# A change to a kernel

A Trainium2 kernel in raw Bass. Each change is traced through the code before it is run; then its result is given, and at the end why.

## The inputs

The reference program's inputs, by name, type and shape:

~~~text
x: float32 [6250, 256]
src: int32 [100000]
dst: int32 [100000]
edge_attr_65: float32 [100000, 65]
edge_weight: float32 [100000]
L0_gnn_W_e1: float32 [256, 64]
L0_gnn_b_e1: float32 [256]
L0_gnn_W_e2: float32 [256, 256]
L0_gnn_b_e2: float32 [256]
L0_gnn_W_le: float32 [256, 256]
L0_gnn_b_le: float32 [256]
L0_gnn_W_g1: float32 [256, 256]
L0_gnn_b_g1: float32 [256]
L0_gnn_ln_g: float32 [256]
L0_gnn_ln_b: float32 [256]
L0_gnn_W_g2: float32 [256, 256]
L0_gnn_b_g2: float32 [256]
L1_gnn_Wc: float32 [256, 240]
L1_gnn_Wp: float32 [64, 16]
L1_gnn_attn_src: float32 [1, 4, 64]
L1_gnn_attn_dst: float32 [1, 4, 64]
L1_gnn_pos_attn_src: float32 [1, 4, 16]
L1_gnn_pos_attn_dst: float32 [1, 4, 16]
L1_gnn_att_comb: float32 [4, 2]
L2_gnn_Wl1: float32 [256, 256]
L2_gnn_bl1: float32 [256]
L2_gnn_Wr1: float32 [256, 256]
L2_gnn_Wl2: float32 [256, 256]
L2_gnn_bl2: float32 [256]
L2_gnn_Wr2: float32 [256, 256]
L2_gnn_Wl3: float32 [256, 256]
L2_gnn_bl3: float32 [256]
L2_gnn_Wr3: float32 [256, 256]
L3_gnn_W_rel: float32 [256, 256]
L3_gnn_b_rel: float32 [256]
L3_gnn_W_root: float32 [256, 256]
L3_gnn_gamma: float32 [256]
L3_gnn_beta: float32 [256]
~~~

## The kernel

This version passes the check below. Parts that the changes do not touch are left out, as marked.

~~~python
import concourse.bass as bass
from concourse import mybir
from contextlib import ExitStack, contextmanager
FP32 = mybir.dt.float32
I32 = mybir.dt.int32
BF16 = mybir.dt.bfloat16
PARTS = 3
ALU = mybir.AluOpType
ACT = mybir.ActivationFunctionType
AX = mybir.AxisListType
P = 128
D = 256
KH = D // P
GE = 512
TI = GE // P
W = 40
H = 4
DH = D // H
RING = 6
# ... lines 20 to 23 left out
def pipelined(eng, count, unroll, stages):
    lags = max(lag for lag, _ in stages)
    ahead = max(0, -min(lag for lag, _ in stages))
    def step(turn, u):
        for lag, f in stages:
            t = turn * unroll + u - lag
            if isinstance(t, int) and not 0 <= t < count:
                continue
            f(t, (u - lag) % unroll, turn + (u - lag) // unroll)
    head = -(-(lags + unroll) // unroll)
    loops = max(0, (count - 1 - ahead) // unroll - head)
    if loops < 2:
        head, loops = 0, 0
    for s in range(-ahead, head * unroll):
        step(s // unroll, s % unroll)
    if loops:
        with eng.Fori(0, loops) as it:
            for u in range(unroll):
                step(it + head, u)
    for s in range((head + loops) * unroll, count + lags):
        step(s // unroll, s % unroll)
def came(s, v, ring, unroll, each):
    return (v * (unroll // ring) + s // ring + 1) * each
# ... lines 47 to 51 left out
def later(t, n):
    return not isinstance(t, int) or t >= n
def gnn_kernel(nc, ins, out, depth):
    N = ins["x"].shape[0]
    E = ins["src"].shape[0]
    NG = -(-E // GE)
    TAILP = (E - GE * (NG - 1)) // TI
    NT = -(-N // P)
    LASTR = N - P * (NT - 1)
    NW = N + W + P
# ... lines 62 to 64 left out
    def rows(t):
        return LASTR if isinstance(t, int) and t == NT - 1 else P
    ctx = ExitStack()
    taken = []
    def sems(tag, names):
        got = [nc.alloc_semaphore(f"{tag}_{n}") for n in names.split()]
        taken.extend(got)
        return got
# ... lines 73 to 77 left out
    def scoped(scope, tag):
        def sb(name, shape, dt=FP32):
            return scope.enter_context(nc.sbuf_tensor(f"{tag}_{name}", shape, dt))
        def ps(name, shape):
            free = 1
            for n in shape[1:]:
                free *= n
            whole = scope.enter_context(nc.psum_tensor(f"{tag}_{name}", [P, -(-free // 512) * 512], FP32))
            flat = whole[0:shape[0], 0:free]
            if len(shape) == 3:
                return flat.rearrange("p (a b) -> p a b", b=shape[2])
            return flat
        return sb, ps
    def dram(name, shape, dt=FP32):
        return nc.dram_tensor(name, shape, dt, kind="Internal").ap()
    with ctx:
        sb, _ = scoped(ctx, "all")
# ... lines 95 to 104 left out
        agg = sb("agg", [P, KH, NW])
# ... lines 106 to 117 left out
        epsc = sb("epsc", [P, 1])
        idx = [sb(f"idx{s}", [P, TI], I32) for s in range(RING)]
        invdeg = sb("invdeg", [P, NT])
        wT = {}
        for n in "Wl1 Wr1 Wl2 Wr2 Wl3 Wr3 W_rel W_root".split():
            wT[n] = sb("T" + n, [P, KH, D])
        rows_of = {}
        for n in "bl1 bl2 bl3".split():
            rows_of[n] = sb("R" + n, [P, D])
# ... lines 127 to 132 left out
        sb, _ = scoped(layer0, "l0")
        for n in "W_g1 W_g2 fuse".split():
            wT[n] = sb("T" + n, [P, KH, D])
        wT["attn"] = sb("Tattn", [P, KH, D + 2 * H])
        w_e1T = sb("w_e1T", [65, D])
        for n in "b_le c2 b_g1 b_g2".split():
            rows_of[n] = sb("R" + n, [P, D])
        def extra_lo(eng, g):
            return eng.value_load(ctrl[0:1, bass.ds(g + c_extra, 1)], min_val=0, max_val=NG * NKW)
        def extra_hi(eng, g):
            return eng.value_load(ctrl[0:1, bass.ds(g + c_extra + 1, 1)], min_val=0, max_val=NG * NKW)
        far = [False]
# ... lines 145 to 156 left out
        def edge_tables():
            with ExitStack() as scope:
                sb, ps = scoped(scope, "et")
                blocks = [(a, min(P, NG - a)) for a in range(0, NG, P)]
                NB = len(blocks)
# ... lines 162 to 169 left out
                last = sb("last", [P, NB])
# ... lines 171 to 180 left out
                ps_b = ps("ps_b", [P, NG])
# ... lines 182 to 444 left out
                        nc.vector.tensor_copy(wT["attn"][:, :, D:D + 2 * H], ps_vt[:, :, :]).then_inc(v, 1)
# ... lines 446 to 544 left out
        def edge_phase(tag, kind, table, width):
            mlp, attn = kind == "mlp", kind == "attn"
            with ExitStack() as scope:
# ... lines 548 to 556 left out
                if mlp:
# ... lines 558 to 562 left out
                    ps_a = ps("ps_a", [65, GE])
                    ps_h = ps("ps_h", [P, KH, GE])
                    ps_e = ps("ps_e", [P, TI, D])
                if attn:
                    dstb = [sb(f"dstb{i}", [W, GE], I32) for i in range(RING)]
                    bound = [sb(f"bound{i}", [H, GE + 1]) for i in range(RING)]
                    dwin = [sb(f"dwin{i}", [W, PARTS * H], BF16) for i in range(RING)]
                    dwinx = sb("dwinx", [W, PARTS * H], BF16)
                    ohT = [sb(f"ohT{i}", [W, GE], BF16) for i in range(2)]
                    ohTx = sb("ohTx", [W, GE], BF16)
                    nbx = sb("nbx", [W, 1])
                    dsum = sb("dsum", [P, TI, H])
                    esc = [sb(f"esc{i}", [P, TI, H]) for i in range(3)]
                    leaky = [sb(f"leaky{i}", [P, TI, H]) for i in range(3)]
                    bel = [sb(f"bel{i}", [P, TI, H]) for i in range(2)]
# ... lines 578 to 585 left out
                    ps_d = ps("ps_d", [P, TI, PARTS * H])
# ... lines 587 to 606 left out
                with nc.Block() as block:
# ... lines 608 to 661 left out
                    def _(dve):
# ... lines 663 to 764 left out
                        def attn_expand(g, s, v):
# ... lines 766 to 773 left out
                            lo, hi = extra_lo(dve, g), extra_hi(dve, g)
                            with between(dve, lo, hi) as q:
                                k = q - lo + 1
                                dve.wait_ge(xd, q + 1)
                                nc.vector.tensor_tensor(
                                    nbx[:, :], nbase[:, bass.ds(g, 1)],
                                    starts[0:W, bass.ds(bounded(dve, k, MAXX - 1), 1)],
                                    ALU.add).then_inc(xnb, 1)
                                dve.wait_ge(xnb, q + 1)
                                nc.vector.tensor_scalar(ohTx[:, :], dstb[s][:, :], nbx[:, :], None,
                                                        ALU.is_equal).then_inc(xohT, 1)
                        def attn_leaky(g, s, v):
                            if far[0]:
                                hi = extra_hi(dve, g)
                                dve.wait_ge(xd, hi + 1)
                            dve.wait_ge(expanded, g + 1)
                            nc.vector.tensor_reduce(dsum[:, :, :],
                                                    ps_d[:, :, :].rearrange("p i (c h) -> p i h c", h=H), AX.X,
                                                    ALU.add).then_inc(dadded, 1)
                            dve.wait_ge(gathered[s], came(s, v, RING, RING, 64))
                            dve.wait_ge(dadded, g + 1)
                            nc.vector.tensor_tensor(esc[s % 3][:, :, :], dsum[:, :, :], G[s][:, :, D:D + H],
                                                    ALU.add).then_inc(added, 1)
# ... lines 797 to 825 left out
                        def attn_message(g, s, v):
# ... lines 827 to 832 left out
                            nc.vector.tensor_tensor(
                                msg[b][:, 0:n, :].rearrange("p i (h d) -> p i h d", h=H),
                                G[s][:, 0:n, 0:D].rearrange("p i (h d) -> p i h d", h=H),
                                eeo[b][:, 0:n, 0:H].unsqueeze(3).broadcast_to([P, n, H, DH]), ALU.mult).then_inc(messaged, 1)
                        nc.vector.memset(xrel[:, :], 0.0).then_inc(xmerged, 1)
                        if attn:
                            nc.vector.memset(nbx[:, :], 0.0).then_inc(xd, 1)
                            nc.vector.memset(eeo[0][:, :, H:H + 1], 1.0)
                            nc.vector.memset(eeo[1][:, :, H:H + 1], 1.0)
                            nc.vector.memset(floor[:, :], -BIG)
                            nc.vector.memset(ownhalf[:, 0:1], 0.0)
                            for i in range(RING):
                                m = nc.vector.memset(bound[i][:, GE:GE + 1], BIG)
                            m.then_inc(onesset, 1)
                            for k in range(KH):
                                hm = headmask[:, k * P:(k + 1) * P:DH]
                                m = nc.vector.tensor_reduce(ownhalf[:, 1 + k:2 + k], hm, AX.X, ALU.add)
                            m.then_inc(onesset, 1)
                            dve.wait_ge(onesset, 2)
                            nc.vector.tensor_scalar(ownhalf[:, 1:], ownhalf[:, 1:], BIG, -BIG, ALU.mult,
# ... lines 853 to 859 stand in the diff
                                      (2, attn_scan), (5, merge), (3, window), (3, attn_message),
                                      (1 - RING, index)]
                        else:
                            stages = [(1 - RING, index), (0, window), (0, further), (1, merge)]
                        either(dve, lambda: pipelined(dve, NG, RING, stages))
                        dve.wait_ge(merged, NG * (2 if attn else 1))
                    @block.tensor
                    def _(pe):
                        def segment_sum(o, m, w, slot_ee):
                            for k in range(KH):
                                for i in range(TI):
                                    last = nc.tensor.matmul(o[:, k, :], m[:, i, k * P:(k + 1) * P], w[:, i, :],
# ... lines 872 to 913 left out
                        def mlp_embed(g, s, v):
                            b = s % 2
                            pe.wait_ge(relued, (g + 1) * KH)
                            if later(g, 1):
                                pe.wait_ge(biased, g)
                            for i in range(TI):
                                for k in range(KH):
                                    m = nc.tensor.matmul(ps_e[:, i, :], hid[b][:, k, i * P:(i + 1) * P],
                                                         wT["fuse"][:, k, :], start=(k == 0), stop=(k == KH - 1))
                            m.then_inc(embedded, 1)
                        def dst_scores(w, o, start):
                            wv, m = o.rearrange("n (p i) -> n i p", i=TI), None
                            for i in range(TI):
                                m = nc.tensor.matmul(ps_d[:, i, :], wv[:, i, :], w, start=start, stop=True)
                            return m
                        def attn_score(g, s, v):
                            b = s % 2
                            if far[0]:
                                lo, hi = extra_lo(pe, g), extra_hi(pe, g)
                            pe.wait_ge(windowed, g + 1)
                            if later(g, 1):
                                pe.wait_ge(dadded, g)
                            pe.nop(nofuse=True)
                            dst_scores(dwin[s][:, :], ohT[b], True).then_inc(expanded, 1)
                            if not far[0]:
                                return
                            with between(pe, lo, hi) as q:
                                pe.wait_ge(xohT, q + 1)
                                pe.wait_ge(xwin, q * 16 + 16)
                                pe.nop(nofuse=True)
                                dst_scores(dwinx[:, :], ohTx, False).then_inc(xd, 1)
                        def attn_turn(g, s, v):
                            b = s % 2
                            pe.wait_ge(leaked, g + 1)
                            if later(g, 2):
                                pe.wait_ge(ran, g - 1)
                            pe.nop(nofuse=True)
# ... lines 951 to 975 left out
                    def _(act):
                        if mlp:
# ... lines 978 to 983 left out
                            def relu_hidden(g, s, v):
# ... lines 985 to 987 left out
                                for k in range(KH):
                                    act.wait_ge(hidden, g * KH + k + 1)
                                    nc.scalar.activation(hid[b][:, k, :], ps_h[:, k, :], ACT.Relu,
                                                         bias=cols_of["b_e1"][:, k:k + 1]).then_inc(relued, 1)
# ... lines 992 to 996 left out
                        if attn:
                            def rescale(g, s, v):
                                act.wait_ge(shifted, g + 1)
# ... lines 1000 to 1014 stand in the diff
                                        m = nc.scalar.activation(msg[b][:, i, h * DH:(h + 1) * DH],
                                                                 G[s][:, i, h * DH:(h + 1) * DH], ACT.Copy,
# ... lines 1017 to 1023 stand in the diff
            weight = wT["W_g1"] if mlp else None
            if anysage:
                weight = wT[{"n2": "Wl1", "n3": "Wl2", "n4": "Wl3"}[tag]]
# ... lines 1027 to 1030 left out
            B = 4
            with ExitStack() as scope:
# ... lines 1033 to 1042 left out
                stats = [sb(f"stats{i}", [P, 6]) for i in range(B)]
                mv = [sb(f"mv{i}", [P, 2]) for i in range(B)]
                sd = [sb(f"sd{i}", [P, 1]) for i in range(B)]
                rstd = [sb(f"rstd{i}", [P, 1]) for i in range(B)]
                dst_ = sb("dst_", [H + 1, P])
                dtile = [sb(f"dtile{i}", [P, H + 1]) for i in range(2)]
                rden = [sb(f"rden{i}", [P, H]) for i in range(2)]
                mlpT = [sb(f"mlpT{i}", [P, KH, P]) for i in range(2)]
# ... lines 1051 to 1083 stand in the diff
                                sp.dma_start(rs[s][0:r, :], resid[bass.ds(t * P, r), :]).then_inc(loaded[s], 16)
                        def store(t, s, v):
                            r = rows(t)
                            sp.wait_ge(finished, t + 1)
# ... lines 1088 to 1091 left out
                            elif not last:
                                sp.wait_ge(outed, t + 1)
                                sp.dma_start(second[bass.ds(t * P, r), :], outt[s][0:r, :]).then_inc(stored[s], 16)
                        if mlp:
# ... lines 1096 to 1102 stand in the diff
                                         dparts[:, 0:NT - 1, :]).then_inc(sdone, 16)
                            sp.dma_start(t_dst[(NT - 1) * P:N, :], dparts[0:LASTR, NT - 1, :]).then_inc(sdone, 16)
# ... lines 1105 to 1110 left out
                    def _(act):
                        def stage(t, s, v):
# ... lines 1113 to 1117 left out
                            if attn:
                                if later(t, 1):
                                    act.wait_ge(dturned, t)
                                nc.scalar.activation(dst_[:, 0:r], den[:, bass.ds(t * P, r)],
# ... lines 1122 to 1139 stand in the diff
                                                         scale=cols_of["ln_g"][:, k:k + 1])
                            m.then_inc(midmoved, 1)
                        def move(t, s, v):
# ... lines 1143 to 1147 left out
                        def out_(t, s, v):
# ... lines 1149 to 1157 left out
                            if mlp:
                                nc.scalar.activation(dall[0:r, bass.ds(t, 1), :],
                                                     ps_n[s % 2][0:r, HCW:HCW + H].unsqueeze(1), ACT.Copy)
# ... lines 1161 to 1173 stand in the diff
                    def _(dve):
                        def norm(t, s, src, dest, base, nroot):
                            r = rows(t)
                            nc.vector.bn_stats(stats[s][0:r, :], src[0:r, :]).then_inc(c, 1)
# ... lines 1178 to 1184 stand in the diff
                                                           rstd[s][0:r, :], ALU.subtract, ALU.mult)
                        def fin_free(t, s, v):
                            if later(t, B):
                                dve.wait_ge(stored[s], v * 16 * ST)
                        def front(t, s, v):
# ... lines 1190 to 1202 stand in the diff
                                nc.vector.tensor_scalar(dtile[b][0:r, H:H + 1], ps_d[0:r, H:H + 1], 1.0, None,
                                                        ALU.max).then_inc(c, 1)
                                dve.wait_ge(c, CH * t + 1)
# ... lines 1206 to 1221 left out
                            else:
# ... lines 1223 to 1227 left out
                                dve.wait_ge(c, CH * t + 1)
                                nc.vector.tensor_scalar(u[s][0:r, :], y[s][0:r, :], 0.0, -1.0, ALU.max,
# ... lines 1230 to 1279 stand in the diff
                            if later(t, B):
                                dve.wait_ge(stored[s], v * 16 * ST)
                            nc.vector.tensor_tensor(outt[s][0:r, :], ps_n[s % 2][0:r, 0:D], rows_of[nbias][0:r, :],
                                                    ALU.add).then_inc(outed, 1)
# ... lines 1284 to 1290 stand in the diff
                                nc.vector.tensor_copy(part, dall[:, :, :]).then_inc(split, 1)
                                dve.wait_ge(split, 2 * k + 1)
                                nc.vector.tensor_tensor(dall[:, :, :], dall[:, :, :], part,
# ... lines 1294 to 1300 stand in the diff
                    def _(pe):
                        def product(o, lhs, w, r, width, sem):
                            for k in range(KH):
                                m = nc.tensor.matmul(o[0:r, 0:width], lhs[:, k, 0:r], w[:, k, 0:width],
                                                     start=(k == 0), stop=(k == KH - 1))
                            m.then_inc(sem, 1)
                        def sum_(t, s, v):
                            r = rows(t)
# ... lines 1309 to 1315 stand in the diff
                                    pe.wait_ge(c, CH * t)
                                pe.nop(nofuse=True)
                                nc.tensor.transpose(ps_d[0:r, :], dst_[:, 0:r], ident[0:H + 1, 0:H + 1]
                                                    ).then_inc(dturned, 1)
                                for k in range(KH):
                                    m = nc.tensor.transpose(ps_a[b][0:r, k * P:(k + 1) * P], st[s][:, k, 0:r],
                                                            ident[:, :])
# ... lines 1323 to 1338 stand in the diff
                            if later(t, 2):
                                pe.wait_ge(moved, t - 1)
                            for k in range(KH):
# ... lines 1342 to 1347 stand in the diff
                            if last:
                                for a in range(KH):
# ... lines 1350 to 1352 left out
                                                             start=(k == 0), stop=(k == KH - 1))
                                m.then_inc(nexted, 1)
# ... lines 1355 to 1363 stand in the diff
                @block.vector
                def _(dve):
                    nc.vector.memset(agg[:, 0, :], 0.0).then_inc(done, 1)
                    dve.wait_ge(done, 2)
# ... lines 1368 to 1370 left out
        def last_phase(tag):
            CW = 512
            NC_ = -(-N // CW)
            with ExitStack() as scope:
# ... lines 1375 to 1427 left out
                B = 4
# ... lines 1429 to 1468 left out
                        def root1(t, s, v):
                            r = rows(t)
                            act.wait_ge(c, t * 5 + 4)
                            nc.scalar.activation(sd2[s][0:r, :], mv2[s][0:r, 1:2], ACT.Sqrt,
                                                 bias=epsc[0:r, :]).then_inc(root, 1)
# ... lines 1474 to 1561 left out
~~~

## The check

Each version is built for the chip and then run in the instruction-level simulator with its race detector on. The run must end, and the outputs must be finite and agree with the reference within bounds. A version can fail by a data race, a semaphore race, a deadlock, NaN or inf, wrong values, a read of memory that it has not written, or a refusal by the build. The simulator fills memory that was never written with NaN and refuses most reads of bytes that still belong to an earlier tile.

## Change 1, to the kernel above

~~~diff
--- before.py
+++ after.py
@@ -853,7 +853,7 @@
                                                     ALU.add).then_inc(onesset, 1)
                             dve.wait_ge(onesset, 3)
                         if mlp:
-                            stages = [(1 - RING, index), (0, mlp_gate), (4, further), (4, merge), (1, window),
+                            stages = [(1 - RING, index), (0, mlp_gate), (3, further), (4, merge), (1, window),
                                       (1, mlp_message)]
                         elif attn:
                             stages = [(3, attn_below), (5, further), (0, attn_expand), (1, attn_leaky),
@@ -1000,15 +1000,17 @@
                                 if later(g, RING):
                                     act.wait_ge(merged, (g - RING + 1) * 2)
                                 nc.scalar.activation(resc[s][:, :], shift[:, :], ACT.Exp).then_inc(rescaled, 1)
-                            def message(g, s, v):
+                            def expo(g, s, v):
                                 b = s % 2
                                 act.wait_ge(belowed, g + 1)
-                                act.wait_ge(gathered[s], came(s, v, RING, RING, 64))
                                 if later(g, 2):
                                     act.wait_ge(summed, g - 1)
                                 nc.scalar.activation(eeo[b][:, :, 0:H], bel[b][:, :, :], ACT.Exp).then_inc(eemade, 1)
                                 nc.scalar.activation(rescf[s][:, :], ps_top[b][:, TI * H:TI * H + KH],
                                                      ACT.Copy).then_inc(eemade, 1)
+                            def message(g, s, v):
+                                b = s % 2
+                                act.wait_ge(gathered[s], came(s, v, RING, RING, 64))
                                 act.wait_ge(eemade, g * 2 + 1)
                                 for i in range(TI - ACT_TI, TI):
                                     for h in range(H):
@@ -1017,7 +1019,7 @@
                                                                  scale=eeo[b][:, i, h:h + 1])
                                 m.then_inc(messaged_a, 1)
                             act.wait_ge(onesset, 3)
-                            pipelined(act, NG, RING, [(3, message), (2, rescale)])
+                            pipelined(act, NG, RING, [(3, expo), (2, rescale), (3, message)])
         def node_phase(tag, kind, resid=None, rtab=None, to=None, second=None):
             mlp, attn, sage, last = (kind == k for k in ("mlp", "attn", "sage", "sagelast"))
             anysage = sage or last
@@ -1051,33 +1053,43 @@
                 ps_a = [ps(f"ps_a{i}", [P, D]) for i in range(2)]
                 ps_t = [ps(f"ps_t{i}", [P, KH, P]) for i in range(2)]
                 ps_n = [ps(f"ps_n{i}", [P, 512]) for i in range(2)]
-                ps_d = ps("ps_d", [P, H + 1])
-                ps_m = ps("ps_m", [P, KH, P])
+                if mlp:
+                    ps_m = ps("ps_m", [P, KH, P])
+                    ps_b = ps("ps_b", [P, D])
+                    (y1, stat1, mean1, root_1, inv1, normed, y2, y2r, stat2, mean2, root_2, inv2) = sems(
+                        tag, "y1 stat1 mean1 root_1 inv1 normed y2 y2r stat2 mean2 root_2 inv2")
+                else:
+                    ps_d = ps("ps_d", [P, H + 1])
+                if last:
+                    means = sb("means", [P, NT])
+                    variances = sb("variances", [P, NT])
+                    rstds = sb("rstds", [P, NT])
+                    yd, ud, eluded, zd, kept, stated, averaged, meaned, rooted, inverted = sems(
+                        tag, "yd ud eluded zd kept stated averaged meaned rooted inverted")
                 if mlp:
                     dall = sb("dall", [P, NT, H])
                     dparts = sb("dparts", [P, NT, PARTS * H], BF16)
                     nowhere = sb("nowhere", [P, PARTS * H], BF16)
                     split, dmoved = sems(tag, "split dmoved")
                 (staged, summed, c, finished, turned, moved, nexted, outed, dstaged, dturned, biased,
-                 root, mid, midmoved, first) = sems(
-                    tag, "staged summed c finished turned moved nexted outed dstaged dturned biased root mid midmoved "
+                 rooted1, mid, midmoved, first) = sems(
+                    tag, "staged summed c finished turned moved nexted outed dstaged dturned biased rooted1 mid midmoved "
                          "first")
                 sdone, = sems(tag, "sdone")
                 loaded = sems(tag, "ld0 ld1 ld2 ld3")
                 stored = sems(tag, "st0 st1 st2 st3")
                 LD = 2 if last else 1
                 ST = 1 if last else 2
-                CH = {"mlp": 9, "attn": 7, "sage": 2, "sagelast": 6}[kind]
+                CH = {"mlp": 0, "attn": 7, "sage": 2, "sagelast": 0}[kind]
                 CE = 1
-                CR = {"mlp": 3, "attn": 6, "sage": 0, "sagelast": 5}[kind]
-                CR1 = 8
+                CR = 6
                 with nc.Block() as block:
                     @block.sync
                     def _(sp):
                         def load(t, s, v):
                             r = rows(t)
                             if later(t, B):
-                                sp.wait_ge(finished, t - B + 1)
+                                sp.wait_ge(zd if last else finished, t - B + 1)
                             if anysage:
                                 sp.dma_start(rd[s][0:r, :], rtab[bass.ds(t * P, r), :]).then_inc(loaded[s], 16)
                             if not sage:
@@ -1096,7 +1108,11 @@
                             sp.wait_ge(first, 1)
                             sp.dma_start(t_dst[N:N + P, :], nowhere[:, :]).then_inc(sdone, 16)
                             sp.wait_ge(sdone, 16)
-                        pipelined(sp, NT, B, [(0, load), (3, store)])
+                        if last:
+                            pipelined(sp, NT, B, [(0, load)])
+                            pipelined(sp, NT, B, [(0, store)])
+                        else:
+                            pipelined(sp, NT, B, [(0, load), (5 if mlp else 3, store)])
                         if mlp:
                             sp.wait_ge(split, 2 * PARTS)
                             sp.dma_start(t_dst[0:(NT - 1) * P, :].rearrange("(t p) c -> p t c", p=P),
@@ -1122,18 +1138,27 @@
                                                      ACT.Copy).then_inc(dstaged, 1)
                         def exp_(t, s, v):
                             r = rows(t)
-                            act.wait_ge(c, CH * t + CE)
+                            if last:
+                                act.wait_ge(yd, t + 1)
+                            else:
+                                act.wait_ge(c, CH * t + CE)
                             nc.scalar.activation(e[s][0:r, :], y[s][0:r, :], ACT.Exp).then_inc(biased, 1)
-                        def root1(t, s, v, n=0):
-                            r = rows(t)
-                            act.wait_ge(c, CH * t + (CR1 if n else CR))
-                            m = nc.scalar.activation(sd[s][0:r, :], mv[s][0:r, 1:2], ACT.Sqrt, bias=epsc[0:r, :])
-                            m.then_inc(root, 1)
-                        def root2(t, s, v):
-                            root1(t, s, v, 1)
+                        def root(t, s, after, count, done):
+                            r = rows(t)
+                            act.wait_ge(after, count)
+                            nc.scalar.activation(sd[s][0:r, :], mv[s][0:r, 1:2], ACT.Sqrt,
+                                                 bias=epsc[0:r, :]).then_inc(done, 1)
+                        def keep(t, s, v):
+                            r = rows(t)
+                            act.wait_ge(zd, t + 1)
+                            nc.scalar.activation(agg[0:r, :, bass.ds(t * P, P)],
+                                                 u[s][0:r, :].rearrange("p (k n) -> p k n", k=KH),
+                                                 ACT.Copy).then_inc(kept, 1)
                         def mid_(t, s, v):
                             r = rows(t)
                             act.wait_ge(mid, t + 1)
+                            if later(t, 2):
+                                act.wait_ge(biased, t - 1)
                             for k in range(KH):
                                 m = nc.scalar.activation(mlpT[s % 2][:, k, 0:r], ps_m[:, k, 0:r], ACT.Relu,
                                                          bias=cols_of["ln_b"][:, k:k + 1],
@@ -1161,13 +1186,21 @@
                             nc.scalar.activation(outt[s][0:r, :], ps_n[s % 2][0:r, 0:OUTW], ACT.Copy
                                                  ).then_inc(outed, 1)
                         if mlp:
-                            pipelined(act, NT, B, [(0, stage), (1, root1), (1, mid_), (1, root2), (1, move), (1, out_)])
+                            pipelined(act, NT, B, [
+                                (0, stage), (4, move), (2, mid_),
+                                (3, lambda t, s, v: root(t, s, mean2, t + 1, root_2)),
+                                (1, lambda t, s, v: root(t, s, mean1, t + 1, root_1)), (4, out_)])
                         elif attn:
-                            pipelined(act, NT, B, [(0, stage), (1, root1), (1, move)])
+                            pipelined(act, NT, B, [
+                                (0, stage), (1, lambda t, s, v: root(t, s, c, CH * t + CR, rooted1)), (1, move)])
                         elif sage:
                             pipelined(act, NT, B, [(0, stage), (1, exp_), (1, move)])
                         else:
-                            pipelined(act, NT, B, [(0, stage), (1, exp_), (1, root1), (1, move), (1, out_)])
+                            pipelined(act, NT, B, [(0, stage), (2, keep), (1, exp_)])
+                            act.wait_ge(meaned, NT)
+                            nc.scalar.activation(rstds[:, :], variances[:, :], ACT.Sqrt,
+                                                 bias=epsc[:, :]).then_inc(rooted, 1)
+                            pipelined(act, NT, B, [(0, move), (1, out_)])
                         if last or mlp:
                             act.wait_ge(outed, NT)
                     @block.vector
@@ -1178,7 +1211,7 @@
                             dve.wait_ge(c, CH * t + base + 1)
                             dve.nop(nofuse=True)
                             nc.vector.bn_aggr(mv[s][0:r, :], stats[s][0:r, :]).then_inc(c, 1)
-                            dve.wait_ge(root, nroot)
+                            dve.wait_ge(rooted1, nroot)
                             nc.vector.reciprocal(rstd[s][0:r, :], sd[s][0:r, :]).then_inc(c, 1)
                             dve.wait_ge(c, CH * t + base + 3)
                             return nc.vector.tensor_scalar(dest[0:r, :], src[0:r, :], mv[s][0:r, 0:1],
@@ -1190,13 +1223,7 @@
                             r = rows(t)
                             b = s % 2
                             dve.wait_ge(loaded[s], (v + 1) * 16 * LD)
-                            if mlp:
-                                dve.wait_ge(summed, t + 1)
-                                nc.vector.tensor_tensor(y[s][0:r, :], ps_a[b][0:r, :], rows_of["b_g1"][0:r, :],
-                                                        ALU.add).then_inc(c, 1)
-                                dve.wait_ge(c, CH * t + 1)
-                                norm(t, s, y[s], u[s], 1, t * 2 + 1).then_inc(c, 1)
-                            elif attn:
+                            if attn:
                                 dve.wait_ge(dturned, t + 1)
                                 dve.wait_ge(summed, t + 1)
                                 nc.vector.tensor_scalar(dtile[b][0:r, 0:H], ps_d[0:r, 0:H], 1e-30, None, ALU.max)
@@ -1230,50 +1257,89 @@
                                                         ALU.add).then_inc(c, 1)
                                 dve.wait_ge(c, CH * t + 2)
                                 dve.wait_ge(biased, t + 1)
-                                if sage:
-                                    fin_free(t, s, v)
-                                    nc.vector.scalar_tensor_tensor(out=fin[s][0:r, :], in0=e[s][0:r, :], scalar=1.0,
-                                                                   in1=u[s][0:r, :], op0=ALU.min, op1=ALU.add
-                                                                   ).then_inc(finished, 1)
-                                else:
-                                    nc.vector.scalar_tensor_tensor(out=y[s][0:r, :], in0=e[s][0:r, :], scalar=1.0,
-                                                                   in1=u[s][0:r, :], op0=ALU.min, op1=ALU.add
-                                                                   ).then_inc(c, 1)
-                                    dve.wait_ge(c, CH * t + 3)
-                                    nc.vector.tensor_tensor(u[s][0:r, :], y[s][0:r, :], rs[s][0:r, :], ALU.add
-                                                            ).then_inc(c, 1)
-                                    dve.wait_ge(c, CH * t + 4)
-                                    fin_free(t, s, v)
-                                    nc.vector.bn_stats(stats[s][0:r, :], u[s][0:r, :]).then_inc(first, 1)
-                                    dve.wait_ge(first, t + 1)
-                                    dve.nop(nofuse=True)
-                                    nc.vector.bn_aggr(mv[s][0:r, :], stats[s][0:r, :]).then_inc(c, 1)
-                                    dve.wait_ge(root, t + 1)
-                                    nc.vector.reciprocal(rstd[s][0:r, :], sd[s][0:r, :]).then_inc(c, 1)
-                                    dve.wait_ge(c, CH * t + 6)
-                                    nc.vector.tensor_scalar(fin[s][0:r, :], u[s][0:r, :], mv[s][0:r, 0:1],
-                                                            rstd[s][0:r, :], ALU.subtract, ALU.mult
-                                                            ).then_inc(finished, 1)
-                        def back(t, s, v):
-                            r = rows(t)
-                            b = s % 2
+                                fin_free(t, s, v)
+                                nc.vector.scalar_tensor_tensor(out=fin[s][0:r, :], in0=e[s][0:r, :], scalar=1.0,
+                                                               in1=u[s][0:r, :], op0=ALU.min, op1=ALU.add
+                                                               ).then_inc(finished, 1)
+                        def mlp_first(t, s, v):
+                            r = rows(t)
+                            dve.wait_ge(summed, t + 1)
+                            nc.vector.tensor_tensor(y[s][0:r, :], ps_a[s % 2][0:r, :], rows_of["b_g1"][0:r, :],
+                                                    ALU.add).then_inc(y1, 1)
+                            dve.wait_ge(y1, t + 1)
+                            nc.vector.bn_stats(stats[s][0:r, :], y[s][0:r, :]).then_inc(stat1, 1)
+                            dve.wait_ge(stat1, t + 1)
+                            dve.nop(nofuse=True)
+                            nc.vector.bn_aggr(mv[s][0:r, :], stats[s][0:r, :]).then_inc(mean1, 1)
+                        def mlp_norm(t, s, v):
+                            r = rows(t)
+                            dve.wait_ge(root_1, t + 1)
+                            nc.vector.reciprocal(rstd[s][0:r, :], sd[s][0:r, :]).then_inc(inv1, 1)
+                            dve.wait_ge(inv1, t + 1)
+                            nc.vector.tensor_scalar(u[s][0:r, :], y[s][0:r, :], mv[s][0:r, 0:1], rstd[s][0:r, :],
+                                                    ALU.subtract, ALU.mult).then_inc(normed, 1)
+                        def mlp_second(t, s, v):
+                            r = rows(t)
                             dve.wait_ge(biased, t + 1)
-                            nc.vector.tensor_tensor(y[s][0:r, :], ps_a[b][0:r, :], rows_of["b_g2"][0:r, :],
-                                                    ALU.add).then_inc(c, 1)
-                            dve.wait_ge(c, CH * t + 6)
-                            nc.vector.tensor_tensor(y[s][0:r, :], y[s][0:r, :], rs[s][0:r, :], ALU.add
-                                                    ).then_inc(first, 1)
-                            dve.wait_ge(first, t + 2)
+                            dve.wait_ge(normed, t + 1)
+                            nc.vector.tensor_tensor(y[s][0:r, :], ps_b[0:r, :], rows_of["b_g2"][0:r, :],
+                                                    ALU.add).then_inc(y2, 1)
+                            dve.wait_ge(y2, t + 1)
+                            dve.wait_ge(loaded[s], (v + 1) * 16 * LD)
+                            nc.vector.tensor_tensor(y[s][0:r, :], y[s][0:r, :], rs[s][0:r, :],
+                                                    ALU.add).then_inc(y2r, 1)
+                            dve.wait_ge(y2r, t + 1)
+                            nc.vector.bn_stats(stats[s][0:r, :], y[s][0:r, :]).then_inc(stat2, 1)
+                            dve.wait_ge(stat2, t + 1)
+                            dve.nop(nofuse=True)
+                            nc.vector.bn_aggr(mv[s][0:r, :], stats[s][0:r, :]).then_inc(mean2, 1)
+                        def mlp_final(t, s, v):
+                            r = rows(t)
+                            dve.wait_ge(root_2, t + 1)
+                            nc.vector.reciprocal(rstd[s][0:r, :], sd[s][0:r, :]).then_inc(inv2, 1)
+                            dve.wait_ge(inv2, t + 1)
                             fin_free(t, s, v)
-                            nc.vector.bn_stats(stats[s][0:r, :], y[s][0:r, :]).then_inc(c, 1)
-                            dve.wait_ge(c, CH * t + 7)
-                            dve.nop(nofuse=True)
-                            nc.vector.bn_aggr(mv[s][0:r, :], stats[s][0:r, :]).then_inc(c, 1)
-                            dve.wait_ge(root, t * 2 + 2)
-                            nc.vector.reciprocal(rstd[s][0:r, :], sd[s][0:r, :]).then_inc(c, 1)
-                            dve.wait_ge(c, CH * t + 9)
                             nc.vector.tensor_scalar(fin[s][0:r, :], y[s][0:r, :], mv[s][0:r, 0:1], rstd[s][0:r, :],
                                                     ALU.subtract, ALU.mult).then_inc(finished, 1)
+                        def last_sum(t, s, v):
+                            r = rows(t)
+                            dve.wait_ge(loaded[s], (v + 1) * 16 * LD)
+                            dve.wait_ge(summed, t + 1)
+                            nc.vector.scalar_tensor_tensor(out=y[s][0:r, :], in0=ps_a[s % 2][0:r, :],
+                                                           scalar=invdeg[0:r, bass.ds(t, 1)],
+                                                           in1=rd[s][0:r, :], op0=ALU.mult, op1=ALU.add
+                                                           ).then_inc(yd, 1)
+                            dve.wait_ge(yd, t + 1)
+                            if later(t, B):
+                                dve.wait_ge(kept, t - B + 1)
+                            nc.vector.tensor_scalar(u[s][0:r, :], y[s][0:r, :], 0.0, -1.0, ALU.max,
+                                                    ALU.add).then_inc(ud, 1)
+                        def last_elu(t, s, v):
+                            r = rows(t)
+                            dve.wait_ge(biased, t + 1)
+                            dve.wait_ge(ud, t + 1)
+                            nc.vector.scalar_tensor_tensor(out=y[s][0:r, :], in0=e[s][0:r, :], scalar=1.0,
+                                                           in1=u[s][0:r, :], op0=ALU.min, op1=ALU.add
+                                                           ).then_inc(eluded, 1)
+                            dve.wait_ge(eluded, t + 1)
+                            nc.vector.tensor_tensor(u[s][0:r, :], y[s][0:r, :], rs[s][0:r, :],
+                                                    ALU.add).then_inc(zd, 1)
+                            dve.wait_ge(zd, t + 1)
+                            nc.vector.bn_stats(stats[s][0:r, :], u[s][0:r, :]).then_inc(stated, 1)
+                            dve.wait_ge(stated, t + 1)
+                            dve.nop(nofuse=True)
+                            nc.vector.bn_aggr(mv[s][0:r, :], stats[s][0:r, :]).then_inc(averaged, 1)
+                            dve.wait_ge(averaged, t + 1)
+                            nc.vector.tensor_copy(means[0:r, bass.ds(t, 1)], mv[s][0:r, 0:1])
+                            nc.vector.tensor_copy(variances[0:r, bass.ds(t, 1)], mv[s][0:r, 1:2]
+                                                  ).then_inc(meaned, 1)
+                        def last_norm(t, s, v):
+                            r = rows(t)
+                            fin_free(t, s, v)
+                            nc.vector.tensor_scalar(fin[s][0:r, :].rearrange("p (k n) -> p k n", k=KH),
+                                                    agg[0:r, :, bass.ds(t * P, P)], means[0:r, bass.ds(t, 1)],
+                                                    rstds[0:r, bass.ds(t, 1)], ALU.subtract, ALU.mult
+                                                    ).then_inc(finished, 1)
                         def addbias(t, s, v):
                             r = rows(t)
                             dve.wait_ge(nexted, t + 1)
@@ -1284,7 +1350,7 @@
                         if mlp:
                             nc.vector.memset(dall[:, :, :], 0.0)
                             nc.vector.memset(nowhere[:, :], 0.0).then_inc(first, 1)
-                            pipelined(dve, NT, B, [(0, front), (0, back)])
+                            pipelined(dve, NT, B, [(2, mlp_norm), (3, mlp_second), (1, mlp_first), (3, mlp_final)])
                             dve.wait_ge(outed, NT)
                             for k in range(PARTS):
                                 part = dparts[:, :, k * H:(k + 1) * H]
@@ -1294,7 +1360,13 @@
                                                         ALU.subtract).then_inc(split, 1)
                                 dve.wait_ge(split, 2 * k + 2)
                         elif last:
-                            pipelined(dve, NT, B, [(0, front)])
+                            nc.vector.memset(variances[:, :], 1.0)
+                            pipelined(dve, NT, B, [(2, last_elu), (1, last_sum)])
+                            dve.wait_ge(rooted, 1)
+                            nc.vector.reciprocal(rstds[:, :], rstds[:, :]).then_inc(inverted, 1)
+                            dve.wait_ge(inverted, 1)
+                            dve.wait_ge(kept, NT)
+                            pipelined(dve, NT, B, [(0, last_norm)])
                         else:
                             pipelined(dve, NT, B, [(0, front), (1, addbias)])
                     @block.tensor
@@ -1309,7 +1381,7 @@
                             b = s % 2
                             pe.wait_ge(staged, t + 1)
                             if later(t, 2):
-                                pe.wait_ge(finished, t - 1)
+                                pe.wait_ge(y1 if mlp else yd if last else finished, t - 1)
                             if attn:
                                 pe.wait_ge(dstaged, t + 1)
                                 if later(t, 1):
@@ -1323,16 +1395,20 @@
                                 m.then_inc(summed, 1)
                             else:
                                 product(ps_a[b], st[s], weight, r, D, summed)
-                        def middle(t, s, v):
-                            r = rows(t)
-                            b = s % 2
-                            pe.wait_ge(c, CH * t + 5)
+                        def mid_turn(t, s, v):
+                            r = rows(t)
+                            pe.wait_ge(normed, t + 1)
+                            if later(t, 1):
+                                pe.wait_ge(midmoved, t)
                             for k in range(KH):
                                 m = nc.tensor.transpose(ps_m[:, k, 0:r], u[s][0:r, k * P:(k + 1) * P],
                                                         ident[0:r, 0:r])
                             m.then_inc(mid, 1)
+                        def second_product(t, s, v):
                             pe.wait_ge(midmoved, t + 1)
-                            product(ps_a[b], mlpT[b], wT["W_g2"], r, D, biased)
+                            if later(t, 1):
+                                pe.wait_ge(y2, t)
+                            product(ps_b, mlpT[s % 2], wT["W_g2"], rows(t), D, biased)
                         def turn(t, s, v):
                             r = rows(t)
                             pe.wait_ge(finished, t + 1)
@@ -1342,6 +1418,8 @@
                                 m = nc.tensor.transpose(ps_t[s % 2][:, k, 0:r], fin[s][0:r, k * P:(k + 1) * P],
                                                         ident[0:r, 0:r])
                             m.then_inc(turned, 1)
+                        def table(t, s, v):
+                            r = rows(t)
                             pe.wait_ge(moved, t + 1)
                             if later(t, 2):
                                 pe.wait_ge(outed, t - 1)
@@ -1355,9 +1433,13 @@
                             else:
                                 product(ps_n[s % 2], hT[s], nxt, r, NXW, nexted)
                         if mlp:
-                            pipelined(pe, NT, B, [(0, sum_), (0, middle), (0, turn)])
+                            pipelined(pe, NT, B, [(4, turn), (2, mid_turn), (1, sum_), (4, table),
+                                                  (2, second_product)])
+                        elif last:
+                            pipelined(pe, NT, B, [(0, sum_)])
+                            pipelined(pe, NT, B, [(0, turn), (1, table)])
                         else:
-                            pipelined(pe, NT, B, [(0, sum_), (1, turn)])
+                            pipelined(pe, NT, B, [(0, sum_), (1, turn), (1, table)])
         def clear_agg(tag):
             done, = sems(tag, "cleared")
             with nc.Block() as block:
~~~

### Trace

1. Hunks in order.
   - Edge DVE list, mlp: `further` lag goes 4 to 3.
   - Edge ACT, attn: `message` splits into `expo` (writes `eeo`, `rescf`) and `message` (writes `msg`), with `rescale` between them.
   - Node allocation: `ps_m`, `ps_b` and 12 semaphores for mlp; `ps_d` for the others; `means`, `variances`, `rstds` and 10 semaphores for last; `root` becomes `rooted1`; `CH`, `CR` change.
   - SP: last loads wait on `zd` and all stores follow all loads; mlp store lag 5.
   - ACT: `root` function, `keep` into `agg`, extra wait in `mid_`, new lists.
   - DVE: mlp in four stages, last in `last_sum`, `last_elu`, `last_norm`.
   - PE: `sum_` wait, `mid_turn`, `second_product`, `turn`/`table`, new lists.

2. `further` at lag 3. At step n the DVE runs further(n-3), then merge(n-4). Its body is left out, and so are the PE and gather orders. The sage list `(0, window), (0, further), (1, merge)` also has further one group ahead of merge, which is similar but does not prove this case. The printed window(n-1) and mlp_message(n-1) lie two steps before further needs that group. No fault can be shown from these lines.

3. `expo`, `rescale`, `message`. At step 10 ACT runs expo(7), rescale(8), message(7).
   - expo(7) waits `belowed` 8 and `summed` 6, then makes `eemade` 15 and 16. message(7) waits `eemade` 15, so `eeo` is complete before it is used as scale.
   - Does message lose the guard on `msg[b]`? The `summed` wait stays on the same ACT queue, ahead of it.
   - Can `rescf[s]` overwrite group 1? rescale(7), at step 9, waited `merged` (7-5)*2 = 4, so both merges of group 1 are done.
   - Can rescale(8) in front of message(7) close a cycle? It needs `shifted` 9. On DVE, scan(8) comes at step 10 ahead of message(7) and merge(5), and further(5) ahead of it concerns older groups. A cycle needs the PE to sum group 7 before some input of scan(8). The PE list is left out, so this stays an unproved risk.

4. PSUM and names. Each `ps` rounds up to whole banks: `ps_a` 2, `ps_t` 2, `ps_n` 2, plus `ps_m` 1 and `ps_b` 1 gives 8, the number the Trainium skill's PSUM page allows. The other kinds use 7. `ps_d` is printed in use only under attn. The semaphore `root` has its printed waits renamed, and the ACT function of that name is local. `CH*t+CR` for attn is still 7t+6.

5. mlp schedule, step n:
   - ACT: stage(n), move(n-4), mid_(n-2), root2(n-3), root1(n-1), out_(n-4).
   - DVE: norm(n-2), second(n-3), first(n-1), final(n-3).
   - PE: turn(n-4), mid_turn(n-2), sum_(n-1), table(n-4), second_product(n-2).

   Take n=6. turn(2) needs final(2), from step 5. mid_turn(4) needs norm(4), which needs root1(4) from step 5. sum_(5) needs stage(5). mid_(4) needs mid_turn(4). second_product(4) needs mid_(4) and `y2` 4, from second(3); that needs `biased` 4, from second_product(3) in step 5. root2(3) needs second(3). root1(5) needs first(5), which needs sum_(5). final(3) needs root2(3). table(2) needs move(2), which needs turn(2). No edge points back.

   At step 1 only stage(1), first(0), sum_(0) and root1(0) run, besides load(1). In the tail the last tile passes the same chain.

6. mlp storage.
   - `ps_a[b]`: sum_(t) waits `y1` t-1, after first(t-2) read it.
   - `ps_m`: mid_turn(t) waits `midmoved` t. `ps_b`: second_product(t) waits `y2` t.
   - `mlpT[s%2]`: mid_(t) waits `biased` t-1, which is second_product(t-2).
   - `u[s]`: norm(t) overwrites what mid_turn(t-4) read. norm waits `root_1` t+1, and ACT ran mid_(t-1) before root1(t), so that transpose is complete.
   - `sd[s]`: root2(t) follows second(t), past `inv1`; root1(t+4) follows first(t+4), past `inv2` of t.
   - `y[s]`: second(t) waits `normed`, so norm's read is over.
   - `fin[s]`: root2(t) follows ACT's move(t-1), so turn(t-4) has read it; `stored` covers the DMA.
   - `rs[s]`: second waits `loaded`, and load(t+4) waits `finished` t+1.

7. SP for mlp. load(n) waits `finished` n-3, from final(n-4) at step n-1, which needs store(n-8). Store at lag 5 puts that at SP step n-3, earlier on the queue. With lag 5, head is ceil(9/4)=3, so the smallest looped tile is 12-5=7, at least B=4, and `later` on a loop value is truthful. The largest is below NT-1, so `rows` is P there.

8. last, first part. At step n ACT runs stage(n), keep(n-2), exp_(n-1); DVE runs last_elu(n-2), last_sum(n-1).
   - exp_(n-2) precedes last_elu(n-2) by one step, keep follows `zd`, and sum_(t) waits `yd` t-1. No cycle appears.
   - Would a deferred `finished` block anything? `load` now uses `zd`. The waits of `stage`, lines 1113 to 1117, are left out. A wait there on `finished` would stop last at tile 4; nothing printed says there is one.
   - `u[s]`: last_sum(t) waits `kept` t-3, so keep(t-4) is done. `e[s]`: exp_(t) follows `yd` of t, which the DVE reaches only past `eluded` of t-4.

9. `keep` into `agg`. It writes 128 columns at t*P; the end is NT*P, below N+P and inside NW = N+W+P. The source `[r, 256]` viewed as `[r, 2, 128]` matches. Could it destroy sums not yet staged? keep(t) waits `zd` t+1, which follows sum_(t) and so stage(t); its columns belong to tile t alone. The unused columns past N hold finite values, and last_norm reads only rows 0:r, which keep wrote.

10. Statistics. `variances` is set whole to 1.0 before the copies, so ACT's full read of `[P, NT]` meets no unwritten row. ACT waits `meaned` NT. The means copy precedes the counted copy on the DVE's in-order queue, and the later wait on `rooted`, which follows `meaned`, leaves a long chain before its use. `rstds` is wholly written by Sqrt and inverted after `rooted`; the `inverted` wait guards its use as a pointer scalar, which the Trainium skill's VectorE page measured as stale when two consecutive DVE ops have no semaphore between them. All operands are fp32 in SBUF.

11. last, second part. At step n PE runs turn(n), table(n-1); ACT runs move(n), out_(n-1); DVE runs last_norm(n), waiting store(n-4). That store needs at most out_(n-4), from step n-3. SP issues stores only after the loads, and loads need only `zd`, so they end. For attn and sage, turn then table at lag 1 is the former order.

12. Weighing. No printed line shows a race, a cycle or an unwritten read. The remaining risks rest on unseen lines: the PE order behind rescale before message, and stage's wait in last; either would be a deadlock. The riskiest new access is `keep` overwriting `agg`, closed by `act.wait_ge(zd, t + 1)` before it and `dve.wait_ge(kept, NT)` after it. The forecast is that the version passes.

Verdict before the run: it passes the check (chance of passing: 77 in 100).

### Result

The version failed with a data race.

~~~text
RaceCondition: Single-core race (core 0)
WRITE(n4_fin0) without proper synchronization with prior op READ(n4_fin0) which is PE instruction #15624, but this WRITE is only synchronized with PE instructions through #15623.
Prior Instruction I-40994 :  PE Matmult wait:S[n4_finished]>=1 out=[dt.float32@n4_ps_t0_set:[[512, 128], [1, 128]]] in=[dt.float32@all_ident_set:[[128, 128], [1, 128]], dt.float32@n4_fin0_set:[[256, 128], [1, 128]]] start_tensor_calc=True stop_tensor_calc=True is_transpose=True tile_size=(128, 128) tile_position=(0, 0) 
Current Instruction I-40869 : DVE TensorScalarPtr out=[dt.float32@n4_fin0_set:[[256, 128], [1, 256]]] in=[dt.float32@all_agg_set:R[DVE_tmp_40876][[12836, 128], [6418, 2], [1, 128]], dt.float32@n4_means_set:R[DVE_tmp_40880][[49, 128], [1, 1]], dt.float32@n4_rstds_set:R[DVE_tmp_40882][[49, 128], [1, 1]]] op0=AluOpType.subtract reverse0=False op1=AluOpType.mult reverse1=False apply_transpose=False is_tensor_scalar_addr=False is_scalar_tensor_tensor=False is_tensor_tensor_scan=False negate_second_output=False  update:S[n4_finished]++1
~~~

## Trying a fix

The WRITE is `last_norm(4)` into `fin[0]`. The READ, PE #15624, waiting `n4_finished` >= 1, is a transpose of `turn(0)`. The DVE is synchronized with the PE only through #15623, before that transpose. `last_norm(4)` calls `fin_free`, which waits `stored[0]` >= 16. Store(0) follows `finished` 1, as turn(0) does, so it evidently does not order that read. Formerly `front(4)` waited `summed` 5, and sum_(4) followed turn(2) on the PE. The change runs every `sum_` before the first `turn`, so `last_norm` waits on no transpose. Each tile from 4 on needs turn(t-4) complete: `turned` t-3. Waiting in `last_norm` reaches only this kind; attn and sage keep the `summed` order, and mlp has `root_2` behind move(t-1).

~~~diff
--- before.py
+++ after.py
@@ -1336,4 +1336,6 @@
                         def last_norm(t, s, v):
                             r = rows(t)
+                            if later(t, B):
+                                dve.wait_ge(turned, t - B + 1)
                             fin_free(t, s, v)
                             nc.vector.tensor_scalar(fin[s][0:r, :].rearrange("p (k n) -> p k n", k=KH),
~~~

`turned` is raised by the second transpose of each tile, so t-3 covers both reads of `fin[s]` by turn(t-4); `stored` still covers the DMA. No cycle appears: turn(t-4) needs `finished` t-3, from last_norm(t-4), and `moved` t-5. With lag 0 the smallest looped tile is 4, equal to B, so the guard holds. A remaining risk is a fault in left-out lines of `store` or `out_`, or in the phase behind n4, that this race hid. Chance of passing: 86 in 100.

The patched version passed the check.

The pass confirms that this race is gone and that the new wait brings no deadlock; the patched version was not run on a chip. It cures the fault. `last_norm` may lead `turn` by at most four tiles, as the four `fin` slots require. "Formerly `front(4)` waited `summed` 5" and "attn and sage keep the `summed` order" guess in part: of the waits on `summed` in `front` for last, attn and sage, only attn's `dve.wait_ge(summed, t + 1)` is printed. The wait of mlp's `move` on `turned` is also in left-out lines.

## Why change 1 failed

`dve.wait_ge(turned, t - B + 1)` waits for the count that `turn(t-B)` posts on its last transpose. That one count is enough, since the Trainium skill's TensorE page has matmuls complete in program order. Before the change, a `summed` wait likely did this work.

The engines run independently, so without this wait a chip could transpose overwritten rows when the PE falls far enough behind; this was not run on a chip.

The trace in hindsight. Step 11 went wrong: "last_norm(n), waiting store(n-4). That store needs at most out_(n-4)". It used the store to rule out a deadlock and never asked whether the store proves that PE has read `fin[s]`. An upper bound on what the store waits for cannot show that it waits for `turn`. Step 6 did ask this for mlp and closed it through ACT's `move`; for last there is no DVE wait on ACT between `turn(t-4)` and `last_norm(t)`.

The printed code pointed to it, though lines 1088 to 1091 of `store` are left out: the printed wait on `outed` stands under `elif not last:`, and the PE list was split into two calls.

Step 12 limited the remaining risks to two deadlocks and left this race out. It named `keep` into `agg` as the riskiest access; the reuse of `fin` was riskier. The two deadlocks it feared do not occur: the patched version, which keeps both orders, passed.

To carry over. When a pipelined loop is split in two, list for each reused buffer every reader on another engine, and check that at least one of the writer's remaining waits follows that reader itself, directly or through a chain, and not merely another reader released by the same semaphore.
